# A change to a kernel

A Trainium2 kernel in Tile. Each change is traced through the code before it is run; then its result is given, and at the end why.

## The inputs

From the reference program:

~~~python
kernel_name = 'mk_seq_postln_d1_jaxref_r4_9f0d09'
~~~

The reference program's inputs, by name, type and shape:

~~~text
L0_attn_query: float32 [16, 512, 256]
L0_attn_wq: float32 [256, 256]
L0_attn_wk: float32 [256, 256]
L0_attn_wv: float32 [256, 256]
L0_attn_wo: float32 [256, 256]
L0_attn_Aq: float32 [256, 8]
L0_attn_Bq: float32 [8, 256]
L0_attn_Av: float32 [256, 8]
L0_attn_Bv: float32 [8, 256]
L0_ffn_W_exp: float32 [256, 1024]
L0_ffn_b_exp: float32 [1024]
L0_ffn_up_weights: float32 [10, 512, 2, 2]
L0_ffn_up_bias: float32 [1024]
L0_ffn_down_weights: float32 [10, 512, 2, 2]
L0_ffn_W_con: float32 [1024, 256]
L0_ffn_b_con: float32 [256]
L0_ffn_down_bias: float32 [256]
~~~

## The kernel

This version passes the check below.

~~~python
from collections import deque
from contextlib import ExitStack
import numpy as np
import concourse.bass as bass
import concourse.tile as tile
from concourse import mybir
from concourse.masks import make_identity
from concourse._compat import with_exitstack
F32 = mybir.dt.float32
BF16 = mybir.dt.bfloat16
AF = mybir.ActivationFunctionType
ALU = mybir.AluOpType
PSUM = bass.MemoryType.PSUM
P = 128
NH = 16
DH = 16
HG = 32
NG = P // HG
NS = 10
NSP = 7
LN_EPS = 1e-5
MASKED = -float(2**30)
HUGE = 3.0e38
LORA_SCALE = 32.0 / 8.0
QK_SCALE = 1.0 / DH**0.5
BEHIND = 3
@with_exitstack
def decoder_layer(
    ctx: ExitStack,
    tc: tile.TileContext,
    x: bass.AP,
    xT: bass.AP,
    wq: bass.AP,
    wk: bass.AP,
    wv: bass.AP,
    wo: bass.AP,
    aqT: bass.AP,
    bq: bass.AP,
    avT: bass.AP,
    bv: bass.AP,
    wexpT: bass.AP,
    coef_up: bass.AP,
    coef_dn: bass.AP,
    up_bias: bass.AP,
    wcon: bass.AP,
    b_con: bass.AP,
    down_bias: bass.AP,
    rope: bass.AP,
    perms: bass.AP,
    out: bass.AP,
):
    nc = tc.nc
    B, T, D = x.shape
    NT = T // P
    NC = D // P
    DHID = wcon.shape[0]
    NHC = DHID // P
    DA = D + 1
    NQ = NC * 2
    const = ctx.enter_context(tc.tile_pool(name="const", bufs=1))
    small = ctx.enter_context(tc.tile_pool(name="small", bufs=2))
    ring2 = ctx.enter_context(tc.tile_pool(name="ring2", bufs=2))
    zpool = ctx.enter_context(tc.tile_pool(name="z", bufs=3))
    ppool = ctx.enter_context(tc.tile_pool(name="probs", bufs=2))
    hpool = ctx.enter_context(tc.tile_pool(name="hid", bufs=1))
    ps_w = ctx.enter_context(tc.tile_pool(name="ps_w", bufs=3, space=PSUM))
    ps_a = ctx.enter_context(tc.tile_pool(name="ps_a", bufs=1, space=PSUM))
    ps_b = ctx.enter_context(tc.tile_pool(name="ps_b", bufs=1, space=PSUM))
    ps_pv = ctx.enter_context(tc.tile_pool(name="ps_pv", bufs=1, space=PSUM))
    def bank(name, shape):
        return ps_w.tile(shape, F32, tag="w", name=name)
    wqk = const.tile([P, NC, 2 * D], F32, name="wqk")
    wv_sb = const.tile([P, NC, D], F32, name="wv_sb")
    wo_sb = const.tile([P, NC, D], F32, name="wo_sb")
    rope_sb = const.tile([P, 2, T], F32, name="rope_sb")
    lora = const.tile([8, 4, D], F32, name="lora")
    for n, src in enumerate((aqT, bq, avT, bv)):
        nc.sync.dma_start(lora[:, n, :], src)
    nc.scalar.dma_start(wqk[:, :, 0:D], wq.rearrange("(c p) e -> p c e", p=P))
    nc.sync.dma_start(wqk[:, :, D : 2 * D], wk.rearrange("(c p) e -> p c e", p=P))
    xTs, zs = {}, {}
    def load_xT(b):
        xTs[b] = ring2.tile([P, NC, T], F32, tag="xT", name=f"xT_{b}")
        nc.sync.dma_start(xTs[b], xT[b].rearrange("(c p) t -> p c t", p=P))
    def load_x(b):
        zs[b] = zpool.tile([P, NT, D], F32, tag="z", name=f"z_{b}")
        nc.sync.dma_start(zs[b], x[b].rearrange("(t p) d -> p t d", p=P))
    load_xT(0)
    nc.scalar.dma_start(rope_sb, rope)
    nc.scalar.dma_start(wv_sb, wv.rearrange("(c p) e -> p c e", p=P))
    ya = hpool.tile([P, NHC, DA], F32, tag="h", name="ya")
    nc.scalar.dma_start(ya, wexpT.rearrange("(c p) d -> p c d", p=P))
    coefs = const.tile([P, 2, NS, NHC, 2], F32, name="coefs")
    nc.scalar.dma_start(coefs[:, 0], coef_up)
    nc.scalar.dma_start(coefs[:, 1], coef_dn)
    perm_sb = const.tile([P, NSP, P], F32, name="perm_sb")
    nc.scalar.dma_start(perm_sb, perms)
    ubias = const.tile([P, NHC], F32, name="ubias")
    nc.scalar.dma_start(ubias, up_bias)
    wdn = const.tile([P, NHC, D], F32, name="wdn")
    nc.scalar.dma_start(wdn, wcon.rearrange("(c p) d -> p c d", p=P))
    nc.scalar.dma_start(wo_sb, wo.rearrange("(c p) e -> p c e", p=P))
    bias2 = const.tile([P, 2, D], F32, name="bias2")
    nc.scalar.dma_start(bias2[:, 0, :], b_con.partition_broadcast(P))
    nc.scalar.dma_start(bias2[:, 1, :], down_bias.partition_broadcast(P))
    yb = const.tile([P, NHC, DA], F32, name="yb")
    wup = yb.rearrange("p c d -> p (c d)")[:, 0 : NC * DHID].rearrange(
        "p (c e) -> p c e", c=NC
    )
    hbias = const.tile([P, NHC], F32, name="hbias")
    ident = const.tile([P, P], F32, name="ident")
    make_identity(nc, ident)
    causal = const.tile([P, T], F32, name="causal")
    nc.gpsimd.memset(causal, 0.0)
    nc.gpsimd.affine_select(
        out=causal[:, T - P : T],
        in_=causal[:, T - P : T],
        pattern=[[-1, P]],
        compare_op=ALU.is_ge,
        fill=MASKED,
        base=0,
        channel_multiplier=1,
    )
    junk = const.tile([P, T], BF16, name="junk")
    ones_row = const.tile([NG, T], F32, name="ones_row")
    nc.gpsimd.memset(ones_row, 1.0)
    zero_row = const.tile([NG, T], F32, name="zero_row")
    nc.gpsimd.memset(zero_row, 0.0)
    power = const.tile([P, NT], F32, name="power")
    nc.gpsimd.memset(power, -0.5)
    for n, w_sb in ((0, wqk), (2, wv_sb)):
        for c in range(NC):
            pl = bank(f"pl_{n}_{c}", [P, D])
            nc.tensor.matmul(
                pl, lora[:, n, c * P : (c + 1) * P], lora[:, n + 1, :], start=True, stop=True
            )
            nc.vector.scalar_tensor_tensor(
                w_sb[:, c, 0:D], pl, LORA_SCALE, w_sb[:, c, 0:D], ALU.mult, ALU.add
            )
    nc.vector.tensor_scalar(wqk[:, :, 0:D], wqk[:, :, 0:D], QK_SCALE, None, ALU.mult)
    NR = 2
    qz, kz, vaugs, mxs = [], [], [], []
    for r in range(NR):
        qz.append([const.tile([P, 2, T], F32, name=f"qz{r}_{c}") for c in range(NC)])
        kz.append([const.tile([P, 2, T], F32, name=f"kz{r}_{c}") for c in range(NC)])
        for c in range(NC):
            nc.gpsimd.memset(qz[r][c][:, 1, :], 0.0)
            nc.gpsimd.memset(kz[r][c][:, 1, :], 0.0)
        vaug = const.tile([P, NT, NH, HG], F32, name=f"vaug{r}")
        nc.gpsimd.memset(vaug[:, :, :, DH:HG], 1.0)
        vaugs.append(vaug)
        mx = const.tile([P, NT, P], F32, name=f"mx{r}")
        nc.gpsimd.memset(mx, 0.0)
        mxs.append(mx)
    def slots(ap, first, count):
        return ap.rearrange("(g i) t -> g i t", i=HG)[:, first : first + count, :]
    for r in range(NR):
        for c in range(NC):
            nc.sync.dma_start(
                slots(kz[r][c][:, 1, :], 0, 1), ones_row.rearrange("g (o t) -> g o t", o=1)
            )
    def stage_matrix(side, s, c):
        off = small.tile([P, P], F32, tag="off", name=f"off_{side}_{s}_{c}")
        nc.gpsimd.tensor_scalar(
            off, perm_sb[:, s, :], coefs[:, side, s, c, 1:2], None, ALU.mult
        )
        m = small.tile([P, P], F32, tag="sm", name=f"sm_{side}_{s}_{c}")
        nc.vector.scalar_tensor_tensor(
            m, ident, coefs[:, side, s, c, 0:1], off, ALU.mult, ALU.add
        )
        return m
    def within_chunk(side, s, c, y, dst, cols):
        m = stage_matrix(side, s, c)
        pb = bank(f"pb_{side}_{s}_{c}", [P, cols])
        nc.tensor.matmul(pb, m, y[:, c, :], start=True, stop=True)
        nc.scalar.copy(dst[:, c, :], pb)
    def across_chunks(side, s, c, src, dst, cols):
        other = c ^ (1 << (s - NSP))
        t = small.tile([P, cols], F32, tag="cross", name=f"cross_{side}_{s}_{c}")
        nc.gpsimd.tensor_scalar(
            t, src[:, other, :], coefs[:, side, s, c, 1:2], None, ALU.mult
        )
        nc.vector.scalar_tensor_tensor(
            dst[:, c, :], src[:, c, :], coefs[:, side, s, c, 0:1], t, ALU.mult, ALU.add
        )
    def up_done(d):
        for half in range(2):
            pt = bank(f"ptw_{d}_{half}", [P, 4, P])
            for n in range(4):
                nc.tensor.transpose(
                    pt[:, n, :], ya[:, 4 * half + n, d * P : (d + 1) * P], ident
                )
            nc.vector.tensor_copy(
                wup[:, d, half * 4 * P : (half + 1) * 4 * P],
                pt.rearrange("p n q -> p (n q)"),
            )
    def fold_tasks():
        yd = ya[:, :, 0:D]
        for s in range(NSP):
            for c in range(NHC):
                dst = yb if s == NSP - 1 else ya
                yield lambda s=s, c=c, d=dst: within_chunk(0, s, c, ya, d, DA)
        for s in range(NSP, NS):
            src, dst = (yb, ya) if (s - NSP) % 2 == 0 else (ya, yb)
            for c in range(NHC):
                yield lambda s=s, c=c, a=src, d=dst: across_chunks(0, s, c, a, d, DA)
        yield lambda: nc.vector.tensor_add(
            hbias, ya[:, :, D : D + 1].rearrange("p c o -> p (c o)"), ubias
        )
        for d in range(NC):
            yield lambda d=d: up_done(d)
        for n, s in enumerate(range(NS - 1, NSP - 1, -1)):
            src, dst = (wdn, yd) if n % 2 == 0 else (yd, wdn)
            for c in range(NHC):
                yield lambda s=s, c=c, a=src, d=dst: across_chunks(1, s, c, a, d, D)
        for s in range(NSP - 1, -1, -1):
            src = yd if s == NSP - 1 else wdn
            for c in range(NHC):
                yield lambda s=s, c=c, a=src: within_chunk(1, s, c, a, wdn, D)
        yield lambda: nc.vector.tensor_add(bias2[:, 0, :], bias2[:, 0, :], bias2[:, 1, :])
    def project(b, side, c):
        pq = bank(f"pqk_{b}_{side}_{c}", [P, T])
        e = side * D + c * P
        for d in range(NC):
            nc.tensor.matmul(
                pq, wqk[:, d, e : e + P], xTs[b][:, d, :], start=(d == 0), stop=(d == NC - 1)
            )
        own = ring2.tile([P, T], F32, tag="own", name=f"own_{b}_{side}_{c}")
        nc.scalar.copy(own, pq)
        swap = ring2.tile([P, T], F32, tag="swap", name=f"swap_{b}_{side}_{c}")
        for e in range(2):
            nc.sync.dma_start(
                swap.rearrange("(i two) t -> i two t", two=2)[:, e, :],
                own.rearrange("(i two) t -> i two t", two=2)[:, 1 - e, :],
            )
        return own, swap
    def turn(b, side, c, own, swap):
        z = (qz, kz)[side][b % NR][c]
        nc.gpsimd.tensor_tensor(own, own, rope_sb[:, 0, :], ALU.mult)
        nc.gpsimd.tensor_tensor(swap, swap, rope_sb[:, 1, :], ALU.mult)
        nc.gpsimd.tensor_tensor(z[:, 0, :], own, swap, ALU.add)
        if side == 0:
            nc.sync.dma_start(z[:, 1, :], z[:, 0, :])
            nc.sync.dma_start(
                slots(z[:, 1, :], 0, 1), zero_row.rearrange("g (o t) -> g o t", o=1)
            )
        else:
            for g in range(NG):
                odd = slice(HG * g + DH, HG * (g + 1))
                nc.sync.dma_start(z[odd, 1, :], z[odd, 0, :])
            nc.sync.dma_start(
                slots(z[:, 0, :], DH, 1), ones_row.rearrange("g (o t) -> g o t", o=1)
            )
    def project_v(b, t):
        pv = bank(f"pvv_{b}_{t}", [P, D])
        for d in range(NC):
            nc.tensor.matmul(
                pv,
                xTs[b][:, d, t * P : (t + 1) * P],
                wv_sb[:, d, :],
                start=(d == 0),
                stop=(d == NC - 1),
            )
        nc.scalar.copy(vaugs[b % NR][:, t, :, 0:DH], pv.rearrange("p (h i) -> p h i", i=DH))
    def largest(b, c, par, t, pair):
        n = (t + 1) * P
        ps = ps_a.tile([P, 2, T], F32, tag="a", name=f"pm_{b}_{c}_{par}_{t}_{pair}")
        q, k = qz[b % NR][c], kz[b % NR][c]
        mms = []
        for i in range(2):
            g = 2 * pair + i
            rows = slice(HG * g, HG * g + (HG if par else DH))
            mms.append(
                lambda i=i, rows=rows: nc.tensor.matmul(
                    ps[:, i, 0:n],
                    q[rows, par, t * P : n],
                    k[rows, par, 0:n],
                    start=True,
                    stop=True,
                )
            )
        def after():
            for i in range(2):
                g = 2 * pair + i
                col = HG * g + (0 if par else DH)
                nc.vector.tensor_tensor_reduce(
                    out=junk[:, 0:n],
                    in0=ps[:, i, 0:n],
                    in1=causal[:, T - n : T],
                    scale=-1.0,
                    scalar=HUGE,
                    op0=ALU.add,
                    op1=ALU.min,
                    accum_out=mxs[c][:, t, col : col + 1],
                )
        return mms, after
    def place_largest(b, c):
        pt = bank(f"ptm_{b}_{c}", [P, NT, P])
        for t in range(NT):
            nc.tensor.transpose(pt[:, t, :], mxs[c][:, t, :], ident)
        mT = ring2.tile([P, T], F32, tag="mT", name=f"mT_{b}_{c}")
        nc.scalar.copy(mT, pt.rearrange("p t q -> p (t q)"))
        q = qz[b % NR][c]
        nc.sync.dma_start(slots(q[:, 0, :], DH, 1), slots(mT, DH, 1))
        nc.sync.dma_start(slots(q[:, 1, :], 0, 1), slots(mT, 0, 1))
    state = {}
    def weights(b, c, par, k, pair):
        n = T - k * P
        ps = ps_b.tile([P, 2, T], F32, tag="b", name=f"pe_{b}_{c}_{par}_{k}_{pair}")
        qt, kt = qz[b % NR][c], kz[b % NR][c]
        if pair == 0:
            state["pT"] = ppool.tile([P, NG, T], F32, tag="pT", name=f"pT_{b}_{c}_{par}_{k}")
        pT = state["pT"]
        mms = []
        for i in range(2):
            g = 2 * pair + i
            rows = slice(HG * g, HG * g + (HG if par else DH + 1))
            mms.append(
                lambda i=i, rows=rows: nc.tensor.matmul(
                    ps[:, i, 0:n],
                    kt[rows, par, k * P : (k + 1) * P],
                    qt[rows, par, k * P : T],
                    start=True,
                    stop=True,
                )
            )
        def after():
            nc.scalar.activation(
                pT[:, 2 * pair : 2 * pair + 2, 0:n], ps[:, :, 0:n], AF.Exp
            )
            nc.gpsimd.affine_select(
                out=pT[:, 2 * pair : 2 * pair + 2, 0:P],
                in_=pT[:, 2 * pair : 2 * pair + 2, 0:P],
                pattern=[[0, 2], [1, P]],
                compare_op=ALU.is_ge,
                fill=0.0,
                base=0,
                channel_multiplier=-1,
            )
        return mms, after, pT
    def weigh(b, c, par, k, pT):
        if k == 0:
            state["po"] = ps_pv.tile([P, T], F32, tag="pv", name=f"po_{b}_{c}_{par}")
        po = state["po"]
        n = T - k * P
        for g in range(NG):
            h = 2 * NG * c + 2 * g + par
            nc.tensor.matmul(
                po[HG * g : HG * (g + 1), k * P : T],
                vaugs[b % NR][:, k, h, :],
                pT[:, g, 0:n],
                start=(k == 0),
                stop=(k == NT - 1),
            )
        if k == NT - 1:
            normalize_heads(b, c, par, po)
    def normalize_heads(b, c, par, po):
        if (c, par) == (0, 0):
            state["o", b] = ring2.tile([P, NT, NH, DH], F32, tag="o", name=f"o_{b}", bufs=1)
        oT = ring2.tile([P, T], F32, tag="oT", name=f"oT_{b}_{c}_{par}")
        nc.scalar.copy(oT, po)
        state["back", b, c, par] = oT
    def turn_back(b, c, par):
        oT = state.pop(("back", b, c, par))
        pt = bank(f"pto_{b}_{c}_{par}", [P, NT, P])
        for t in range(NT):
            nc.tensor.transpose(pt[:, t, :], oT[:, t * P : (t + 1) * P], ident)
        heads = pt.rearrange("p t (g i) -> p t g i", i=HG)
        rec = small.tile([P, NT, NG, 1], F32, tag="rec", name=f"rec_{b}_{c}_{par}")
        nc.vector.reciprocal(rec, heads[:, :, :, DH : DH + 1])
        o = state["o", b].rearrange("p t (c g two) i -> p t c g two i", c=NC, two=2)
        nc.vector.tensor_tensor(
            o[:, :, c, :, par, :],
            heads[:, :, :, 0:DH],
            rec.to_broadcast([P, NT, NG, DH]),
            ALU.mult,
        )
    def project_out(b, t):
        of = state["o", b][:, t, :, :].rearrange("p h i -> p (h i)")
        pc = bank(f"ptc_{b}_{t}", [P, NC, P])
        for c in range(NC):
            nc.tensor.transpose(pc[:, c, :], of[:, c * P : (c + 1) * P], ident)
        ocT = small.tile([P, NC, P], F32, tag="ocT", name=f"ocT_{b}_{t}")
        nc.scalar.copy(ocT, pc)
        pw = bank(f"pwo_{b}_{t}", [P, D])
        for c in range(NC):
            nc.tensor.matmul(
                pw, ocT[:, c, :], wo_sb[:, c, :], start=(c == 0), stop=(c == NC - 1)
            )
        z = zs[b]
        nc.vector.tensor_add(z[:, t, :], pw, z[:, t, :])
        stats_of(1, b, t)
    def stats_of(which, b, t):
        if t == 0:
            state["stats", which, b] = small.tile(
                [P, NT, 2], F32, tag=f"stats{which}", name=f"stats{which}_{b}"
            )
        bn = small.tile([P, nc.vector.BN_STATS_DIM], F32, tag="bn", name=f"bn{which}_{b}_{t}")
        nc.vector.bn_stats(bn, zs[b][:, t, :])
        nc.vector.bn_aggr(state["stats", which, b][:, t, :], bn)
    def normalize(which, b):
        stats = state.pop(("stats", which, b))
        var = small.tile([P, NT], F32, tag="var", name=f"var{which}_{b}")
        nc.vector.tensor_scalar(var, stats[:, :, 1], LN_EPS, None, ALU.add)
        rstd = small.tile([P, NT], F32, tag="rstd", name=f"rstd{which}_{b}")
        nc.gpsimd.tensor_tensor(rstd, var, power, ALU.pow)
        for t in range(NT):
            nc.vector.tensor_scalar(
                zs[b][:, t, :],
                zs[b][:, t, :],
                stats[:, t, 0:1],
                rstd[:, t : t + 1],
                ALU.subtract,
                ALU.mult,
            )
    def turn_x1(b, c):
        if c == 0:
            state["x1T", b] = ring2.tile([P, NC, T], F32, tag="x1T", name=f"x1T_{b}", bufs=1)
        pt = bank(f"pt1_{b}_{c}", [P, NT, P])
        for t in range(NT):
            nc.tensor.transpose(pt[:, t, :], zs[b][:, t, c * P : (c + 1) * P], ident)
        nc.vector.tensor_copy(
            state["x1T", b][:, c, :], pt.rearrange("p t q -> p (t q)")
        )
        if c == NC - 1:
            nc.gpsimd.tensor_tensor(
                zs[b],
                zs[b],
                bias2[:, 0:1, :].to_broadcast([P, NT, D]),
                ALU.add,
            )
    def hidden(b, hc):
        if hc == 0:
            state["h", b] = hpool.tile([P, NHC, T], F32, tag="h", name=f"h_{b}")
        ph = bank(f"ph_{b}_{hc}", [P, T])
        for c in range(NC):
            nc.tensor.matmul(
                ph,
                wup[:, c, hc * P : (hc + 1) * P],
                state["x1T", b][:, c, :],
                start=(c == 0),
                stop=(c == NC - 1),
            )
        if hc % 2 == 0:
            nc.vector.tensor_copy(state["h", b][:, hc, :], ph)
        else:
            nc.scalar.copy(state["h", b][:, hc, :], ph)
    def gelus(b):
        h = state["h", b]
        for hc in range(NHC):
            nc.scalar.activation(
                h[:, hc, :], h[:, hc, :], AF.Gelu, bias=hbias[:, hc : hc + 1]
            )
    def contract(b, t, half):
        if half == 0:
            state["py"] = bank(f"py_{b}_{t}", [P, D])
        py = state["py"]
        for hc in range(half * NHC // 2, (half + 1) * NHC // 2):
            nc.tensor.matmul(
                py,
                state["h", b][:, hc, t * P : (t + 1) * P],
                wdn[:, hc, :],
                start=(hc == 0),
                stop=(hc == NHC - 1),
            )
        if half == 1:
            nc.vector.tensor_add(zs[b][:, t, :], py, zs[b][:, t, :])
            stats_of(2, b, t)
    def store(b):
        normalize(2, b)
        nc.sync.dma_start(out[b].rearrange("(t p) d -> p t d", p=P), zs[b])
    last = B * NQ + BEHIND + 12
    others = [[] for _ in range(last)]
    def add(s, f):
        others[max(s, 0)].append(f)
    def queue_project(b, side, c, s):
        def first(b=b, side=side, c=c):
            state["pr", b, side, c] = project(b, side, c)
        def second(b=b, side=side, c=c):
            turn(b, side, c, *state.pop(("pr", b, side, c)))
        add(s, first)
        add(s, second)
    for f in range(1):
        for side in range(2):
            for c in range(NC):
                own = project(0, side, c)
                turn(0, side, c, *own)
        for t in range(NT):
            project_v(0, t)
    fold = list(fold_tasks())
    for b in range(B):
        s = b * NQ
        if b + 1 < B:
            add(s, lambda b=b: load_xT(b + 1))
            for side in range(2):
                queue_project(b + 1, side, 0, s + 1)
            for side in range(2):
                queue_project(b + 1, side, 1, s + 3)
            for t in range(NT):
                add(s + 3, lambda b=b, t=t: project_v(b + 1, t))
        add(s + 2, lambda b=b: place_largest(b, 0))
        add(s + 3, lambda b=b: load_x(b))
        add(s + 4, lambda b=b: place_largest(b, 1))
        for n in range(NQ):
            add(s + BEHIND + n + 1, lambda b=b, n=n: turn_back(b, n // 2, n % 2))
        for t in range(NT):
            add(s + 7, lambda b=b, t=t: project_out(b, t))
        add(s + 7, lambda b=b: normalize(1, b))
        for c in range(NC):
            add(s + 8, lambda b=b, c=c: turn_x1(b, c))
        for hc in range(NHC):
            add(s + 8 if hc < 6 else s + 9, lambda b=b, hc=hc: hidden(b, hc))
        add(s + 9, lambda b=b: gelus(b))
        for t in range(NT):
            for half in range(2):
                add(s + 10 if t < 3 else s + 11, lambda b=b, t=t, h=half: contract(b, t, h))
        add(s + 11, lambda b=b: store(b))
    per_step = -(-len(fold) // 7)
    due = deque()
    for s in range(last):
        mine = others[s] + fold[s * per_step : (s + 1) * per_step]
        given = 0
        m, e = s, s - BEHIND
        for n in range(2 * NT):
            k, pair = n // 2, n % 2
            first, second = [], []
            if 0 <= e < B * NQ:
                b, c, par = e // NQ, e % NQ // 2, e % 2
                mms, after, pT = weights(b, c, par, k, pair)
                first += mms
                second.append(after)
                if pair == 1:
                    due.append((b, c, par, k, pT))
            if 0 <= m < B * NQ:
                b, c, par = m // NQ, m % NQ // 2, m % 2
                mms, after = largest(b, c, par, NT - 1 - k, 1 - pair)
                first += mms
                second.append(after)
            for f in first + second:
                f()
            if due and (pair == 0 or not first):
                weigh(*due.popleft())
            upto = len(mine) * (n + 1) // (2 * NT)
            for f in mine[given:upto]:
                f()
            given = upto
def butterfly_coefficients(w, transposed):
    ns, half = w.shape[:2]
    n = 2 * half
    unit = np.arange(n)
    laid = []
    for s in range(ns):
        stride = 1 << s
        bit = (unit >> s) & 1
        pair = (unit // (2 * stride)) * stride + unit % stride
        into = (s < NSP) != transposed
        other = w[s, pair, 1 - bit, bit] if into else w[s, pair, bit, 1 - bit]
        laid.append(np.stack([w[s, pair, bit, bit], other], axis=-1))
    laid = np.stack(laid).reshape(ns, n // P, P, 2)
    return np.ascontiguousarray(laid.transpose(2, 0, 1, 3))
def rope_table(length):
    i = np.arange(0, DH, 2, dtype=np.float32) / np.float32(DH)
    theta = np.arange(length, dtype=np.float32)[:, None] / np.float32(10000.0) ** i[None, :]
    cos, sin = np.cos(theta), np.sin(theta)
    table = np.stack([np.stack([cos, cos], -1), np.stack([-sin, sin], -1)], axis=1)
    table = table.reshape(length, 2, DH).astype(np.float32).transpose(2, 1, 0)
    return np.tile(table, (P // DH, 1, 1))
def partner_matrices():
    m = np.zeros((P, NSP, P), np.float32)
    unit = np.arange(P)
    for s in range(NSP):
        m[unit, s, unit ^ (1 << s)] = 1.0
    return m
def kernel(**inputs):
    import concourse.bacc as bacc
    from concourse.bass_utils import run_bass_kernel_spmd
    given = {k: np.asarray(v) for k, v in inputs.items()}
    attn = {k[len("L0_attn_") :]: v for k, v in given.items() if k.startswith("L0_attn_")}
    ffn = {k[len("L0_ffn_") :]: v for k, v in given.items() if k.startswith("L0_ffn_")}
    x = attn["query"]
    feeds = {
        "x": x,
        "xT": x.transpose(0, 2, 1),
        "wq": attn["wq"],
        "wk": attn["wk"],
        "wv": attn["wv"],
        "wo": attn["wo"],
        "aqT": attn["Aq"].T,
        "bq": attn["Bq"],
        "avT": attn["Av"].T,
        "bv": attn["Bv"],
        "wexpT": np.concatenate([ffn["W_exp"].T, ffn["b_exp"][:, None]], axis=1),
        "coef_up": butterfly_coefficients(ffn["up_weights"], False),
        "coef_dn": butterfly_coefficients(ffn["down_weights"], True),
        "up_bias": ffn["up_bias"].reshape(-1, P).T,
        "wcon": ffn["W_con"],
        "b_con": ffn["b_con"],
        "down_bias": ffn["down_bias"],
        "rope": rope_table(x.shape[1]),
        "perms": partner_matrices(),
    }
    nc = bacc.Bacc("TRN2", target_bir_lowering=False, num_devices=1)
    arrays, args = {}, []
    for name, a in feeds.items():
        a = np.ascontiguousarray(a)
        arrays[f"in_{name}"] = a
        args.append(
            nc.dram_tensor(
                f"in_{name}", a.shape, mybir.dt.from_np(a.dtype), kind="ExternalInput"
            ).ap()
        )
    out = nc.dram_tensor("out_y", x.shape, F32, kind="ExternalOutput").ap()
    with tile.TileContext(nc) as tc, tc.manual_schedule(engines={mybir.EngineType.PE}):
        decoder_layer(tc, *args, out)
    r = run_bass_kernel_spmd(nc, [arrays], core_ids=[0])
    return r.results[0]["out_y"]
~~~

## The check

Each version is built for the chip and then run in the instruction-level simulator with its race detector on. The run must end, and the outputs must be finite and agree with the reference within bounds. A version can fail by a data race, a semaphore race, a deadlock, NaN or inf, wrong values, a read of memory that it has not written, or a refusal by the build. The simulator fills memory that was never written with NaN and refuses most reads of bytes that still belong to an earlier tile. Tile gives a tile its slot at its first write; tiles of one tag take their slots in the order in which the code first writes them, while other ready work may be reordered; a deadlock over slots is found when the kernel is built.

## Change 1, to the kernel above

~~~diff
--- before.py
+++ after.py
@@ -61,7 +61,7 @@
     small = ctx.enter_context(tc.tile_pool(name="small", bufs=2))
     ring2 = ctx.enter_context(tc.tile_pool(name="ring2", bufs=2))
     zpool = ctx.enter_context(tc.tile_pool(name="z", bufs=3))
-    ppool = ctx.enter_context(tc.tile_pool(name="probs", bufs=2))
+    ppool = ctx.enter_context(tc.tile_pool(name="probs", bufs=3))
     hpool = ctx.enter_context(tc.tile_pool(name="hid", bufs=1))
     ps_w = ctx.enter_context(tc.tile_pool(name="ps_w", bufs=3, space=PSUM))
     ps_a = ctx.enter_context(tc.tile_pool(name="ps_a", bufs=1, space=PSUM))
@@ -138,7 +138,7 @@
                 w_sb[:, c, 0:D], pl, LORA_SCALE, w_sb[:, c, 0:D], ALU.mult, ALU.add
             )
     nc.vector.tensor_scalar(wqk[:, :, 0:D], wqk[:, :, 0:D], QK_SCALE, None, ALU.mult)
-    NR = 2
+    NR = 3
     qz, kz, vaugs, mxs = [], [], [], []
     for r in range(NR):
         qz.append([const.tile([P, 2, T], F32, name=f"qz{r}_{c}") for c in range(NC)])
@@ -146,10 +146,12 @@
         for c in range(NC):
             nc.gpsimd.memset(qz[r][c][:, 1, :], 0.0)
             nc.gpsimd.memset(kz[r][c][:, 1, :], 0.0)
+    for r in range(2):
         vaug = const.tile([P, NT, NH, HG], F32, name=f"vaug{r}")
         nc.gpsimd.memset(vaug[:, :, :, DH:HG], 1.0)
         vaugs.append(vaug)
-        mx = const.tile([P, NT, P], F32, name=f"mx{r}")
+    for c in range(NC):
+        mx = const.tile([P, NT, P], F32, name=f"mx{c}")
         nc.gpsimd.memset(mx, 0.0)
         mxs.append(mx)
     def slots(ap, first, count):
@@ -159,65 +161,74 @@
             nc.sync.dma_start(
                 slots(kz[r][c][:, 1, :], 0, 1), ones_row.rearrange("g (o t) -> g o t", o=1)
             )
-    def stage_matrix(side, s, c):
-        off = small.tile([P, P], F32, tag="off", name=f"off_{side}_{s}_{c}")
-        nc.gpsimd.tensor_scalar(
-            off, perm_sb[:, s, :], coefs[:, side, s, c, 1:2], None, ALU.mult
-        )
-        m = small.tile([P, P], F32, tag="sm", name=f"sm_{side}_{s}_{c}")
-        nc.vector.scalar_tensor_tensor(
-            m, ident, coefs[:, side, s, c, 0:1], off, ALU.mult, ALU.add
-        )
-        return m
     def within_chunk(side, s, c, y, dst, cols):
-        m = stage_matrix(side, s, c)
-        pb = bank(f"pb_{side}_{s}_{c}", [P, cols])
-        nc.tensor.matmul(pb, m, y[:, c, :], start=True, stop=True)
-        nc.scalar.copy(dst[:, c, :], pb)
+        parts = {}
+        def begin():
+            off = small.tile([P, P], F32, tag="off", name=f"off_{side}_{s}_{c}")
+            nc.gpsimd.tensor_scalar(
+                off, perm_sb[:, s, :], coefs[:, side, s, c, 1:2], None, ALU.mult
+            )
+            m = small.tile([P, P], F32, tag="sm", name=f"sm_{side}_{s}_{c}", bufs=3)
+            nc.vector.scalar_tensor_tensor(
+                m, ident, coefs[:, side, s, c, 0:1], off, ALU.mult, ALU.add
+            )
+            parts["m"] = m
+        def rest():
+            pb = bank(f"pb_{side}_{s}_{c}", [P, cols])
+            nc.tensor.matmul(pb, parts["m"], y[:, c, :], start=True, stop=True)
+            nc.scalar.copy(dst[:, c, :], pb)
+        return begin, rest
     def across_chunks(side, s, c, src, dst, cols):
         other = c ^ (1 << (s - NSP))
-        t = small.tile([P, cols], F32, tag="cross", name=f"cross_{side}_{s}_{c}")
-        nc.gpsimd.tensor_scalar(
-            t, src[:, other, :], coefs[:, side, s, c, 1:2], None, ALU.mult
+        parts = {}
+        def begin():
+            t = small.tile([P, cols], F32, tag="cross", name=f"cross_{side}_{s}_{c}", bufs=3)
+            nc.gpsimd.tensor_scalar(
+                t, src[:, other, :], coefs[:, side, s, c, 1:2], None, ALU.mult
+            )
+            parts["t"] = t
+        def rest():
+            nc.vector.scalar_tensor_tensor(
+                dst[:, c, :], src[:, c, :], coefs[:, side, s, c, 0:1], parts["t"],
+                ALU.mult, ALU.add,
+            )
+        return begin, rest
+    def up_done(d, half):
+        pt = bank(f"ptw_{d}_{half}", [P, 4, P])
+        for n in range(4):
+            nc.tensor.transpose(pt[:, n, :], ya[:, 4 * half + n, d * P : (d + 1) * P], ident)
+        nc.vector.tensor_copy(
+            wup[:, d, half * 4 * P : (half + 1) * 4 * P],
+            pt.rearrange("p n q -> p (n q)"),
         )
-        nc.vector.scalar_tensor_tensor(
-            dst[:, c, :], src[:, c, :], coefs[:, side, s, c, 0:1], t, ALU.mult, ALU.add
-        )
-    def up_done(d):
-        for half in range(2):
-            pt = bank(f"ptw_{d}_{half}", [P, 4, P])
-            for n in range(4):
-                nc.tensor.transpose(
-                    pt[:, n, :], ya[:, 4 * half + n, d * P : (d + 1) * P], ident
-                )
-            nc.vector.tensor_copy(
-                wup[:, d, half * 4 * P : (half + 1) * 4 * P],
-                pt.rearrange("p n q -> p (n q)"),
-            )
     def fold_tasks():
         yd = ya[:, :, 0:D]
+        def idle():
+            pass
         for s in range(NSP):
             for c in range(NHC):
-                dst = yb if s == NSP - 1 else ya
-                yield lambda s=s, c=c, d=dst: within_chunk(0, s, c, ya, d, DA)
+                yield within_chunk(0, s, c, ya, yb if s == NSP - 1 else ya, DA)
         for s in range(NSP, NS):
             src, dst = (yb, ya) if (s - NSP) % 2 == 0 else (ya, yb)
             for c in range(NHC):
-                yield lambda s=s, c=c, a=src, d=dst: across_chunks(0, s, c, a, d, DA)
-        yield lambda: nc.vector.tensor_add(
+                yield across_chunks(0, s, c, src, dst, DA)
+        yield idle, lambda: nc.vector.tensor_add(
             hbias, ya[:, :, D : D + 1].rearrange("p c o -> p (c o)"), ubias
         )
         for d in range(NC):
-            yield lambda d=d: up_done(d)
+            for half in range(2):
+                yield idle, lambda d=d, half=half: up_done(d, half)
         for n, s in enumerate(range(NS - 1, NSP - 1, -1)):
             src, dst = (wdn, yd) if n % 2 == 0 else (yd, wdn)
             for c in range(NHC):
-                yield lambda s=s, c=c, a=src, d=dst: across_chunks(1, s, c, a, d, D)
+                yield across_chunks(1, s, c, src, dst, D)
         for s in range(NSP - 1, -1, -1):
             src = yd if s == NSP - 1 else wdn
             for c in range(NHC):
-                yield lambda s=s, c=c, a=src: within_chunk(1, s, c, a, wdn, D)
-        yield lambda: nc.vector.tensor_add(bias2[:, 0, :], bias2[:, 0, :], bias2[:, 1, :])
+                yield within_chunk(1, s, c, src, wdn, D)
+        yield idle, lambda: nc.vector.tensor_add(
+            bias2[:, 0, :], bias2[:, 0, :], bias2[:, 1, :]
+        )
     def project(b, side, c):
         pq = bank(f"pqk_{b}_{side}_{c}", [P, T])
         e = side * D + c * P
@@ -225,20 +236,25 @@
             nc.tensor.matmul(
                 pq, wqk[:, d, e : e + P], xTs[b][:, d, :], start=(d == 0), stop=(d == NC - 1)
             )
-        own = ring2.tile([P, T], F32, tag="own", name=f"own_{b}_{side}_{c}")
-        nc.scalar.copy(own, pq)
-        swap = ring2.tile([P, T], F32, tag="swap", name=f"swap_{b}_{side}_{c}")
+        own = (qz, kz)[side][b % NR][c][:, 0, :]
+        nc.vector.tensor_copy(own, pq)
+        swap = ring2.tile([P, T], F32, tag="swap", name=f"swap_{b}_{side}_{c}", bufs=4)
         for e in range(2):
             nc.sync.dma_start(
                 swap.rearrange("(i two) t -> i two t", two=2)[:, e, :],
                 own.rearrange("(i two) t -> i two t", two=2)[:, 1 - e, :],
             )
-        return own, swap
-    def turn(b, side, c, own, swap):
+        return swap
+    def turn(b, side, c, step):
+        swap = state["pr", b, side, c]
         z = (qz, kz)[side][b % NR][c]
-        nc.gpsimd.tensor_tensor(own, own, rope_sb[:, 0, :], ALU.mult)
-        nc.gpsimd.tensor_tensor(swap, swap, rope_sb[:, 1, :], ALU.mult)
-        nc.gpsimd.tensor_tensor(z[:, 0, :], own, swap, ALU.add)
+        if step == 0:
+            nc.gpsimd.tensor_tensor(z[:, 0, :], z[:, 0, :], rope_sb[:, 0, :], ALU.mult)
+            return
+        if step == 1:
+            nc.gpsimd.tensor_tensor(swap, swap, rope_sb[:, 1, :], ALU.mult)
+            return
+        nc.gpsimd.tensor_tensor(z[:, 0, :], z[:, 0, :], swap, ALU.add)
         if side == 0:
             nc.sync.dma_start(z[:, 1, :], z[:, 0, :])
             nc.sync.dma_start(
@@ -261,10 +277,11 @@
                 start=(d == 0),
                 stop=(d == NC - 1),
             )
-        nc.scalar.copy(vaugs[b % NR][:, t, :, 0:DH], pv.rearrange("p (h i) -> p h i", i=DH))
-    def largest(b, c, par, t, pair):
+        nc.scalar.copy(vaugs[b % 2][:, t, :, 0:DH], pv.rearrange("p (h i) -> p h i", i=DH))
+    def largest(b, c, par, t, pair, other=0):
         n = (t + 1) * P
-        ps = ps_a.tile([P, 2, T], F32, tag="a", name=f"pm_{b}_{c}_{par}_{t}_{pair}")
+        pool, tag = (ps_b, "b") if other else (ps_a, "a")
+        ps = pool.tile([P, 2, T], F32, tag=tag, name=f"pm_{b}_{c}_{par}_{t}_{pair}")
         q, k = qz[b % NR][c], kz[b % NR][c]
         mms = []
         for i in range(2):
@@ -304,9 +321,10 @@
         nc.sync.dma_start(slots(q[:, 0, :], DH, 1), slots(mT, DH, 1))
         nc.sync.dma_start(slots(q[:, 1, :], 0, 1), slots(mT, 0, 1))
     state = {}
-    def weights(b, c, par, k, pair):
+    def weights(b, c, par, k, pair, other=0):
         n = T - k * P
-        ps = ps_b.tile([P, 2, T], F32, tag="b", name=f"pe_{b}_{c}_{par}_{k}_{pair}")
+        pool, tag = (ps_a, "a") if other else (ps_b, "b")
+        ps = pool.tile([P, 2, T], F32, tag=tag, name=f"pe_{b}_{c}_{par}_{k}_{pair}")
         qt, kt = qz[b % NR][c], kz[b % NR][c]
         if pair == 0:
             state["pT"] = ppool.tile([P, NG, T], F32, tag="pT", name=f"pT_{b}_{c}_{par}_{k}")
@@ -347,7 +365,7 @@
             h = 2 * NG * c + 2 * g + par
             nc.tensor.matmul(
                 po[HG * g : HG * (g + 1), k * P : T],
-                vaugs[b % NR][:, k, h, :],
+                vaugs[b % 2][:, k, h, :],
                 pT[:, g, 0:n],
                 start=(k == 0),
                 stop=(k == NT - 1),
@@ -375,13 +393,16 @@
             rec.to_broadcast([P, NT, NG, DH]),
             ALU.mult,
         )
-    def project_out(b, t):
+    def turn_heads(b, t):
         of = state["o", b][:, t, :, :].rearrange("p h i -> p (h i)")
         pc = bank(f"ptc_{b}_{t}", [P, NC, P])
         for c in range(NC):
             nc.tensor.transpose(pc[:, c, :], of[:, c * P : (c + 1) * P], ident)
         ocT = small.tile([P, NC, P], F32, tag="ocT", name=f"ocT_{b}_{t}")
         nc.scalar.copy(ocT, pc)
+        state["ocT", b, t] = ocT
+    def project_out(b, t):
+        ocT = state.pop(("ocT", b, t))
         pw = bank(f"pwo_{b}_{t}", [P, D])
         for c in range(NC):
             nc.tensor.matmul(
@@ -398,13 +419,21 @@
         bn = small.tile([P, nc.vector.BN_STATS_DIM], F32, tag="bn", name=f"bn{which}_{b}_{t}")
         nc.vector.bn_stats(bn, zs[b][:, t, :])
         nc.vector.bn_aggr(state["stats", which, b][:, t, :], bn)
-    def normalize(which, b):
-        stats = state.pop(("stats", which, b))
-        var = small.tile([P, NT], F32, tag="var", name=f"var{which}_{b}")
-        nc.vector.tensor_scalar(var, stats[:, :, 1], LN_EPS, None, ALU.add)
-        rstd = small.tile([P, NT], F32, tag="rstd", name=f"rstd{which}_{b}")
-        nc.gpsimd.tensor_tensor(rstd, var, power, ALU.pow)
-        for t in range(NT):
+    def spread(which, b, t0=0, t1=None):
+        t1 = NT if t1 is None else t1
+        stats = state["stats", which, b]
+        if t0 == 0:
+            state["rstd", which, b] = (
+                small.tile([P, NT], F32, tag="var", name=f"var{which}_{b}"),
+                small.tile([P, NT], F32, tag="rstd", name=f"rstd{which}_{b}"),
+            )
+        var, rstd = state["rstd", which, b]
+        nc.vector.tensor_scalar(var[:, t0:t1], stats[:, t0:t1, 1], LN_EPS, None, ALU.add)
+        nc.gpsimd.tensor_tensor(rstd[:, t0:t1], var[:, t0:t1], power[:, t0:t1], ALU.pow)
+    def normalize(which, b, t0=0, t1=None):
+        t1 = NT if t1 is None else t1
+        stats, rstd = state["stats", which, b], state["rstd", which, b][1]
+        for t in range(t0, t1):
             nc.vector.tensor_scalar(
                 zs[b][:, t, :],
                 zs[b][:, t, :],
@@ -441,10 +470,13 @@
                 start=(c == 0),
                 stop=(c == NC - 1),
             )
-        if hc % 2 == 0:
-            nc.vector.tensor_copy(state["h", b][:, hc, :], ph)
+        h = state["h", b][:, hc, :]
+        if b + 1 == B:
+            nc.scalar.activation(h, ph, AF.Gelu, bias=hbias[:, hc : hc + 1])
+        elif hc % 2 == 0:
+            nc.vector.tensor_copy(h, ph)
         else:
-            nc.scalar.copy(state["h", b][:, hc, :], ph)
+            nc.scalar.copy(h, ph)
     def gelus(b):
         h = state["h", b]
         for hc in range(NHC):
@@ -469,81 +501,108 @@
     def store(b):
         normalize(2, b)
         nc.sync.dma_start(out[b].rearrange("(t p) d -> p t d", p=P), zs[b])
-    last = B * NQ + BEHIND + 12
-    others = [[] for _ in range(last)]
-    def add(s, f):
-        others[max(s, 0)].append(f)
-    def queue_project(b, side, c, s):
-        def first(b=b, side=side, c=c):
-            state["pr", b, side, c] = project(b, side, c)
-        def second(b=b, side=side, c=c):
-            turn(b, side, c, *state.pop(("pr", b, side, c)))
-        add(s, first)
-        add(s, second)
-    for f in range(1):
-        for side in range(2):
-            for c in range(NC):
-                own = project(0, side, c)
-                turn(0, side, c, *own)
+    def finish_tile(b, t):
+        spread(2, b, t, t + 1)
+        normalize(2, b, t, t + 1)
+        nc.sync.dma_start(out[b, t * P : (t + 1) * P, :], zs[b][:, t, :])
+    per = 2 * NT * NQ
+    behind = 2 * NT * BEHIND
+    last = B * per + behind + 64
+    head = 10
+    others = {s: [] for s in range(-head, last)}
+    holes = {}
+    def add(s, f, *args):
+        others[s].append(lambda: f(*args))
+    def start_projection(b, side, c):
+        state["pr", b, side, c] = project(b, side, c)
+    for side in range(2):
+        for c in range(NC):
+            start_projection(0, side, c)
+    for t in range(NT):
+        project_v(0, t)
+    for i, (c, side) in enumerate((c, side) for c in range(NC) for side in range(2)):
+        for step in range(3):
+            add(-head + 2 * i + step // 2, turn, 0, side, c, step)
+    for b in range(B):
+        s = b * per
+        if b + 1 < B:
+            add(s, load_xT, b + 1)
+            holes.setdefault(s + 10, [])
+            for i, (c, side) in enumerate((c, side) for c in range(NC) for side in range(2)):
+                holes[s + 10].append(
+                    lambda b=b, side=side, c=c: start_projection(b + 1, side, c)
+                )
+                for step in range(3):
+                    add(s + 11 + 3 * i + step, turn, b + 1, side, c, step)
+            for t, at in enumerate((25, 26, 26, 27)):
+                add(s + at, project_v, b + 1, t)
+        add(s + 8, load_x, b)
+        add(s + 17, place_largest, b, 0)
+        add(s + 33, place_largest, b, 1)
+        for n in range(NQ):
+            add(s + behind + 2 * NT * n + 11, turn_back, b, n // 2, n % 2)
         for t in range(NT):
-            project_v(0, t)
-    fold = list(fold_tasks())
-    for b in range(B):
-        s = b * NQ
+            add(s + 60 + t, turn_heads, b, t)
+            add(s + 61 + t, project_out, b, t)
+        add(s + 64, spread, 1, b)
+        add(s + 65, normalize, 1, b)
+        for c in range(NC):
+            add(s + 66, turn_x1, b, c)
+        for hc in range(NHC):
+            add(s + 67 + hc, hidden, b, hc)
         if b + 1 < B:
-            add(s, lambda b=b: load_xT(b + 1))
-            for side in range(2):
-                queue_project(b + 1, side, 0, s + 1)
-            for side in range(2):
-                queue_project(b + 1, side, 1, s + 3)
-            for t in range(NT):
-                add(s + 3, lambda b=b, t=t: project_v(b + 1, t))
-        add(s + 2, lambda b=b: place_largest(b, 0))
-        add(s + 3, lambda b=b: load_x(b))
-        add(s + 4, lambda b=b: place_largest(b, 1))
-        for n in range(NQ):
-            add(s + BEHIND + n + 1, lambda b=b, n=n: turn_back(b, n // 2, n % 2))
-        for t in range(NT):
-            add(s + 7, lambda b=b, t=t: project_out(b, t))
-        add(s + 7, lambda b=b: normalize(1, b))
-        for c in range(NC):
-            add(s + 8, lambda b=b, c=c: turn_x1(b, c))
-        for hc in range(NHC):
-            add(s + 8 if hc < 6 else s + 9, lambda b=b, hc=hc: hidden(b, hc))
-        add(s + 9, lambda b=b: gelus(b))
+            holes.setdefault(s + 74, []).insert(0, lambda b=b: gelus(b))
         for t in range(NT):
             for half in range(2):
-                add(s + 10 if t < 3 else s + 11, lambda b=b, t=t, h=half: contract(b, t, h))
-        add(s + 11, lambda b=b: store(b))
-    per_step = -(-len(fold) // 7)
+                add(s + 77 + 2 * t + half, contract, b, t, half)
+            if b + 1 == B:
+                add(s + 79 + 2 * t, finish_tile, b, t)
+        if b + 1 < B:
+            add(s + 84, spread, 2, b)
+            add(s + 85, store, b)
+    fold = list(fold_tasks())
+    upto = per * 2
+    ahead = 0
+    given = 0
     due = deque()
-    for s in range(last):
-        mine = others[s] + fold[s * per_step : (s + 1) * per_step]
-        given = 0
-        m, e = s, s - BEHIND
-        for n in range(2 * NT):
-            k, pair = n // 2, n % 2
-            first, second = [], []
-            if 0 <= e < B * NQ:
-                b, c, par = e // NQ, e % NQ // 2, e % 2
-                mms, after, pT = weights(b, c, par, k, pair)
+    for s in range(-head, last):
+        first, second = [], []
+        m, e = s, s - behind
+        has_m, has_e = 0 <= m < B * per, 0 <= e < B * per
+        for halves in ((0, 1) if has_m != has_e else (0,)):
+            if has_m != has_e and s % 2:
+                break
+            if has_e:
+                n, u = divmod(e, 2 * NT)
+                b, c, par = n // NQ, n % NQ // 2, n % 2
+                k, pair = u // 2, (u + halves) % 2
+                mms, after, pT = weights(b, c, par, k, pair, halves)
                 first += mms
                 second.append(after)
                 if pair == 1:
-                    due.append((b, c, par, k, pT))
-            if 0 <= m < B * NQ:
-                b, c, par = m // NQ, m % NQ // 2, m % 2
-                mms, after = largest(b, c, par, NT - 1 - k, 1 - pair)
+                    due.append((s, (b, c, par, k, pT)))
+            if has_m:
+                n, u = divmod(m, 2 * NT)
+                b, c, par = n // NQ, n % NQ // 2, n % 2
+                k, pair = u // 2, (u + halves) % 2
+                mms, after = largest(b, c, par, NT - 1 - k, 1 - pair, halves)
                 first += mms
                 second.append(after)
-            for f in first + second:
-                f()
-            if due and (pair == 0 or not first):
-                weigh(*due.popleft())
-            upto = len(mine) * (n + 1) // (2 * NT)
-            for f in mine[given:upto]:
-                f()
-            given = upto
+        for f in first + second:
+            f()
+        while due and due[0][0] + 2 <= s:
+            weigh(*due.popleft()[1])
+        for f in others[s]:
+            f()
+        for f in holes.get(s, ()):
+            f()
+        to = len(fold) * (s + head + 1) // (upto + head)
+        while given < min(to, len(fold)):
+            while ahead < min(given + 3, len(fold)):
+                fold[ahead][0]()
+                ahead += 1
+            fold[given][1]()
+            given += 1
 def butterfly_coefficients(w, transposed):
     ns, half = w.shape[:2]
     n = 2 * half
@@ -610,7 +669,10 @@
             ).ap()
         )
     out = nc.dram_tensor("out_y", x.shape, F32, kind="ExternalOutput").ap()
-    with tile.TileContext(nc) as tc, tc.manual_schedule(engines={mybir.EngineType.PE}):
+    E = mybir.EngineType
+    with tile.TileContext(nc) as tc, tc.manual_schedule(
+        engines={E.PE, E.DVE, E.Activation, E.Pool, E.SP}
+    ):
         decoder_layer(tc, *args, out)
     r = run_bass_kernel_spmd(nc, [arrays], core_ids=[0])
     return r.results[0]["out_y"]
~~~

### Trace

1. The hunks in order, with T=512, D=256, NC=2, NT=4, NHC=8, NQ=4 (from `NH*DH`, one-bank `[P, T]` tiles and ten butterfly stages).
   - `probs` goes from 2 to 3 buffers.
   - `NR = 3` gives a third `qz`/`kz` set. `vaugs` stays at 2, and `mxs` is indexed by chunk.
   - Fold tasks become `(begin, rest)` pairs. `sm` and `cross` get 3 buffers, and `up_done` is split by half.
   - `project` writes straight into `z[:, 0, :]`. The tag `own` goes, and `swap` gets 4 buffers.
   - `turn` has three steps. `vaugs` is indexed with `b % 2`.
   - `largest`/`weights` may borrow the other pool (`ps_a`/`ps_b`).
   - `project_out` is split into `turn_heads` and itself; `normalize` into `spread` and itself.
   - The last batch applies Gelu straight from PSUM and stores per tile.
   - The driver becomes a flat step loop with per=32, behind=24, head=10.
   - The manual schedule covers all five engines.

2. Does SBUF still hold everything? Bytes per partition, small tiles rounded to 32.
   - Const: wqk 4096, wv 2048, wo 2048, rope 4096, lora 4096, coefs 1280, perm 3584, ubias 32, wdn 8192, bias2 2048, yb 8224, hbias 32, ident 512, causal 2048, junk 1024, two rows 4096, power 32. That is 47488. Adding qz and kz 49152, vaug 16384 and mx 4096 gives 117120.
   - Small: off 1024, sm 1536, cross 3×1056=3168, rec 128, ocT 2048, stats 128, bn 64, var and rstd 128: 8224.
   - Ring2: xT 8192, swap 8192, mT 4096, o 4096, oT 4096, x1T 4096: 32768.
   - z 12288, probs 24576, h 16384.
   - The total is 211360. The Trainium skill's SBUF page leaves about 208 KiB, which is 212992, after the descriptor scratch. The sum fits with about 1,500 bytes spare, a thin margin.
   - PSUM: 3+2+2+1 = 8 banks, unchanged.

3. With every engine in code order, a slot deadlock needs a tile whose first write does not come after, in the code, the last access to the tile it replaces. Fold tags first: `while ahead < min(given + 3, len(fold))` begins task j+2 before rest j. Live `m` tiles are j, j+1, j+2, which is three, matching `bufs=3`. `cross` is the same. `off` is consumed inside `begin`.

4. Does an early `begin` read stale chunks? `across_chunks` reads `src[:, other, :]` in `begin`. Begin of (s,0) precedes rest of (s-1,6) and (s-1,7); begin of (s,1) precedes only rest of (s-1,7).
   - For s=7,8,9, chunk 0 reads 1,2,4 and chunk 1 reads 0,3,5. None of them is 6 or 7.
   - In the downward order 9,8,7 the partners are 4/5, 2/3, 1/0, also safe.
   - `within_chunk`'s `begin` reads only `perm_sb`, `coefs` and `ident`; `y` is read in `rest`.
   - Upward stages 7,8,9 go yb→ya→yb→ya, so `up_done` finds the result in `ya` and overwrites `yb` only after its last read. Stage 9's first downward rest writes `yd` after all four `up_done` rests.

5. When is the fold finished? There are 56+24+1+4+24+56+1 = 166 tasks. `to = 166*(s+11)//74` reaches 166 at s=63. `turn_x1` reads `bias2` at 66, `hidden(0,0)` first writes the single `h` slot (taken from `ya`) at 67, and `contract` reads `wdn` at 77. All lie after 63.

6. The q/k ring. Batch b+1 writes `qz[(b+1)%3]` at s+10. The earlier user is b-2, whose `weights` end at s-64+55 = s-9. Closed; with two sets, batch b-1 would still be reading at s+23.
   - `own` aliases `z[:, 0, :]`. The two swap DMAs read it before `turn` step 0 multiplies in place, an order Tile records from the accesses.
   - Step 2 adds `swap`, then copies to `z[:, 1, :]`, then writes the zero or ones slots, as needed.
   - All three sets get their memsets and the `kz` ones row, because those loops run over `range(NR)`.
   - Turns end at s+22; `largest(b+1)` starts at s+32. Batch 0 turns occupy -10 to -3, before step 0.

7. `swap` with 4 buffers: four are written at s+10, and the previous four are last read at s-10. Before the loop four are written and read by -3. No fifth tile is live.

8. `vaugs[b % 2]`: `project_v(b+1, 0)` runs at s+25 over batch b-1's copy. The last `weights` of b-1 is at s+23, due at +2, so `weigh` runs at s+25. In the loop `weigh` precedes `others[s]`, so the overwrite follows the last read. This is the tightest margin in the code order.

9. Single and paired modes. At s=0..23 only m runs: even steps issue both pairs, with `halves` 0 and 1 in `ps_a` and `ps_b`, odd steps break. Middle step s=25: e=1 gives k=0, pair=1, in `ps_b`; m=25 gives `largest` pair 0, in `ps_a`. In the tail only e runs, again both pools. Both boundaries are even, so no pair is skipped. Each step's two tiles lie in different two-bank pools, and each pool's reader was emitted in an earlier step.
   - pT: written at s0, weighed at s0+3 (s0+2 in the tail); the next is written at s0+2. At most two are live, against three buffers.
   - `po`: its copy is emitted in the same `weigh` call that stops it, before the next `k == 0`.

10. Maxima: c=0 finishes at step 15 and is placed at 17; c=1 finishes at 31 and is placed at 33. `weights` need them at 24 and 40. `mxs[0]` is rewritten at 32 and `mxs[1]` at 48.

11. `turn_back` n is at 35+8n. `normalize_heads` comes at 33+8n, or 32+8n in the tail, so `state["back", ...]` exists. `oT` has at most two live. `o` (one slot) is last read at s+63 and next written at s+67. `turn_heads` starts at 60, after the last `turn_back` at 59; `project_out` follows one step later, so two `ocT` slots suffice.

12. Layer norm: `project_out(b,3)` and `spread(1)` share step 64, in that appended order; normalize 65, turn 66, hidden 67 to 74. `gelus` is in a hole, hence after hidden 7 and before `contract` at 77. Batch b+1's `h` is first written at 99, after the last contract at 84. z: three live at s+8, since b-3 was stored at s-11.
   - The last batch calls `finish_tile(t)` at 79+2t, after `contract(t,1)` at 78+2t. `spread` at t=0 makes tiles that remain live until 85; no other `var`/`rstd` allocation follows it.
   - The Gelu reads PSUM on ScalarE with an SBUF bias, which the skill's PSUM page allows.

13. Can `py` starve the three `w` banks? It is held from 77+2t to 78+2t. Between those come at most a `place_largest` or one `turn_back` tile, each consumed within its function. Closed; the four projections at s+10 coincide with step 74, when no `py` is held.

14. No fault was found. The riskiest new access is the overwrite of `vaugs[b % 2]` at s+25, closed by `while due and due[0][0] + 2 <= s:` standing before `for f in others[s]:`. The remaining doubt is the SBUF margin of about 1,500 bytes. Forecast: the version builds, ends and agrees with the reference.

Verdict before the run: it passes the check (chance of passing: 86 in 100).

### Result

The version passed the check. It also gave the right result on a Trainium2 chip.

## Why change 1 passed

A near version deadlocked:

~~~text
DeadlockException: Deadlock detected!
Tile own_0_1_0_206 (needed by I-207, InstTensorCopy from kernel.py::240) is waiting for a slot of tag 'own' of pool 'ring2' (bufs=2); all of that tag's slots are held by own_0_0_0_190, own_0_0_1_198.
Tile off_0_0_2_245 (needed by I-246, InstTensorScalarPtr from kernel.py::168) is waiting for a slot of tag 'off' of pool 'small' (bufs=2); all of that tag's slots are held by off_0_0_0_237, off_0_0_1_241.
If the tiles on a line above must be live at the same time, raise bufs= for their tag or give some of them another tag.
  line 673, in kernel: with tile.TileContext(nc) as tc, tc.manual_schedule(
~~~

From that version to this one:

~~~diff
--- before.py
+++ after.py
@@ -237,7 +237,7 @@
                 pq, wqk[:, d, e : e + P], xTs[b][:, d, :], start=(d == 0), stop=(d == NC - 1)
             )
-        own = ring2.tile([P, T], F32, tag="own", name=f"own_{b}_{side}_{c}")
+        own = (qz, kz)[side][b % NR][c][:, 0, :]
         nc.vector.tensor_copy(own, pq)
-        swap = ring2.tile([P, T], F32, tag="swap", name=f"swap_{b}_{side}_{c}")
+        swap = ring2.tile([P, T], F32, tag="swap", name=f"swap_{b}_{side}_{c}", bufs=4)
         for e in range(2):
             nc.sync.dma_start(
@@ -245,15 +245,15 @@
                 own.rearrange("(i two) t -> i two t", two=2)[:, 1 - e, :],
             )
-        return own, swap
+        return swap
     def turn(b, side, c, step):
-        own, swap = state["pr", b, side, c]
+        swap = state["pr", b, side, c]
         z = (qz, kz)[side][b % NR][c]
         if step == 0:
-            nc.gpsimd.tensor_tensor(own, own, rope_sb[:, 0, :], ALU.mult)
+            nc.gpsimd.tensor_tensor(z[:, 0, :], z[:, 0, :], rope_sb[:, 0, :], ALU.mult)
             return
         if step == 1:
             nc.gpsimd.tensor_tensor(swap, swap, rope_sb[:, 1, :], ALU.mult)
             return
-        nc.gpsimd.tensor_tensor(z[:, 0, :], own, swap, ALU.add)
+        nc.gpsimd.tensor_tensor(z[:, 0, :], z[:, 0, :], swap, ALU.add)
         if side == 0:
             nc.sync.dma_start(z[:, 1, :], z[:, 0, :])
~~~

The pass depends on slot releases that respect every engine's code order, since `tc.manual_schedule` now lists all five engines. The easiest place to break was the head, where four `start_projection` calls run before any `turn`.

In the near version each call wrote an `own` tile from a tag of two. The message shows the third, `own_0_1_0_206`, waiting while `own_0_0_0_190` and `own_0_0_1_198` hold both slots. The first is released only after `turn` step 2, on Pool at step -9. At step -10 Pool must first pass four fold `begin` calls: `to` is 166*1//74 = 2, and `given + 3` prepares tasks 0, 1 and 2 before rest 0 and task 3 before rest 1. The third write, `off_0_0_2_245`, waits for a slot that a VectorE `scalar_tensor_tensor` must free. That instruction stands behind the blocked `nc.vector.tensor_copy(own, pq)`. The message names both waits; the engine-order link comes from the code and is likely the whole cycle.

This version writes `own = (qz, kz)[side][b % NR][c][:, 0, :]`, so the copy takes no ring slot and VectorE reaches the reads of `off`. `bufs=4` on `swap` holds all four projections. Whether the aliasing alone, with two `swap` slots, would build is not run. `NR = 3` keeps the early write off a set still being read: batch b-2's last `weights` is at s-9, before s+10.

The trace in hindsight. The forecast was right. Step 3's rule (a tile first written, in code order, not after the last access to the tile it replaces), with step 7's count of four `swap` tiles, decided it. Step 6 noted that `own` aliases `z` but not that this removes a two-slot wait; step 14 named `vaugs` as riskiest instead.

Step 10 is false for batch 0: "c=0 finishes at step 15". There steps 0 to 23 run only `largest`, both pairs on even steps, so c=0 finishes at 14; 15 holds for later batches. Placement at 17 is still later.

The byte sum recounts to 211360, and the build settles the doubt about the roughly 1,500 bytes spare. The chip run also gave the right result.

To carry over. When a manual schedule fixes every engine's order and several producers are hoisted ahead of their consumers, count the tiles of each tag first written before the first release, and follow the release through the other engines' queues, here Pool's `off` and VectorE's `own`.
